# A change to a kernel

A Trainium2 kernel in Tile for eight cores. Each change is traced through the code before it is run; then its result is given, and at the end why.

## The inputs

From the reference program:

~~~python
kernel_name = 'mk_recurrent_d1_jaxref_r8_5989d0'
_drawn_inputs = setup_float32
def setup_float32(seed: int=0):
    np.random.seed(seed)
    _w = jnp.asarray
    def _L0_attn_setup():
        import jax, jax.numpy as jnp
        import numpy as np
        import math
        B, S, DM = (1, 256, 512)
        H, HKV, HD = (32, 8, 128)
        EPS = 1e-06
        NEG_INF = -1e+30
        def _alibi_slopes(n_heads: int) -> np.ndarray:
            start = 2 ** (-2 ** (-(math.log2(n_heads) - 3)))
            return np.array([start * start ** i for i in range(n_heads)], dtype=np.float32)
        def _rmsnorm(t, w):
            tf = t.astype(jnp.float32)
            inv = jax.lax.rsqrt(jnp.mean(tf * tf, axis=-1, keepdims=True) + EPS)
            return (tf * inv * w).astype(t.dtype)
        key = jax.random.key(0)
        ks = jax.random.split(key, 5)
        std = 0.02
        return {'x': jax.random.normal(ks[0], (B, S, DM), dtype=jnp.float32), 'Wq': jax.random.normal(ks[1], (H * HD, DM), dtype=jnp.float32) * std, 'Wk': jax.random.normal(ks[2], (HKV * HD, DM), dtype=jnp.float32) * std, 'Wv': jax.random.normal(ks[3], (HKV * HD, DM), dtype=jnp.float32) * std, 'Wo': jax.random.normal(ks[4], (H * HD, DM), dtype=jnp.float32).T * (std / math.sqrt(2 * 32)), 'q_norm_w': jnp.ones((HD,), dtype=jnp.float32), 'k_norm_w': jnp.ones((HD,), dtype=jnp.float32)}
    _L0_attn_in = _L0_attn_setup()
    def _L0_ffn_setup():
        import jax, jax.numpy as jnp
        import numpy as np
        ALPHA = 32
        R = 16
        SCALING = ALPHA / R
        key = jax.random.key(0)
        k1, k2, k3, k4 = jax.random.split(key, 4)
        B_, S, D = (4, 256, 512)
        H, r, O = (8, R, 512)
        x = jax.random.normal(k1, (B_, S, D), dtype=jnp.float32)
        A = jax.random.normal(k2, (H, r, D), dtype=jnp.float32) * 0.02
        Bm = jax.random.normal(k3, (H, O, r), dtype=jnp.float32) * 0.02
        Wr = jax.random.normal(k4, (H, D), dtype=jnp.float32) * 0.02
        br = jnp.zeros((H,), dtype=jnp.float32)
        return {'x': x, 'A': A, 'B': Bm, 'Wr': Wr, 'br': br}
    _L0_ffn_in = _L0_ffn_setup()
    _d = {'L0_attn_x': _L0_attn_in['x'], 'L0_attn_Wq': _L0_attn_in['Wq'], 'L0_attn_Wk': _L0_attn_in['Wk'], 'L0_attn_Wv': _L0_attn_in['Wv'], 'L0_attn_Wo': _L0_attn_in['Wo'], 'L0_attn_q_norm_w': _L0_attn_in['q_norm_w'], 'L0_attn_k_norm_w': _L0_attn_in['k_norm_w'], 'L0_ffn_A': _L0_ffn_in['A'], 'L0_ffn_B': _L0_ffn_in['B'], 'L0_ffn_Wr': _L0_ffn_in['Wr'], 'L0_ffn_br': _L0_ffn_in['br']}
    _x0 = _d['L0_attn_x']
    _d['L0_attn_x'] = jax.random.normal(jax.random.fold_in(jax.random.key(0), 1), (2, 512, 512), dtype=_x0.dtype)
    del _x0
    return _d
def setup_float32(seed=0):
    import zlib
    import numpy as np
    out = dict(_drawn_inputs(seed))
    spreads = {'L0_attn_q_norm_w': (1.0, 0.6), 'L0_attn_k_norm_w': (1.0, 0.6), 'L0_ffn_br': (0.0, 0.8)}
    factors = {'L0_attn_Wq': 8.0,
     'L0_attn_Wk': 8.0,
     'L0_attn_Wv': 8.0,
     'L0_attn_Wo': 8.0,
     'L0_ffn_A': 8.0,
     'L0_ffn_B': 8.0,
     'L0_ffn_Wr': 8.0}
    for name, (base, spread) in spreads.items():
        noise = np.random.default_rng([zlib.crc32(name.encode()), seed]).standard_normal(out[name].shape)
        drawn = base * np.exp(spread * noise) if base else spread * noise
        out[name] = jnp.asarray(drawn.astype(out[name].dtype))
    for name, factor in factors.items():
        out[name] = (out[name] * factor).astype(out[name].dtype)
    return out
def setup_inputs():
    return {k: jnp.asarray(v).astype(jnp.bfloat16) for k, v in setup_float32(0).items()}
~~~

## The kernel

This version passes the check below.

~~~python
import ml_dtypes
import numpy as np
from concourse import mybir
import concourse.bass as bass
from concourse.libnrt import get_dma_mask_from_physical, logical_to_physical_core_id, PhysicalAddress
BF = mybir.dt.bfloat16
F32 = mybir.dt.float32
AF = mybir.ActivationFunctionType
OP = mybir.AluOpType
AX = mybir.AxisListType
ET = mybir.EngineType
SHIFT = 13.0
GUARD = 68.0 ** 2 / 128.0
ROWMAX = float(np.exp(2.5))
P = 128
def input_shard_spec():
    j = ("core_b", "hbm")
    return {
        "L0_attn_x": ("core_a", None, None),
        "L0_attn_Wq": (j, None),
        "L0_attn_Wk": (j, None),
        "L0_attn_Wv": (j, None),
        "L0_attn_Wo": (None, j),
        "L0_ffn_B": (None, j, None),
    }
def _ranks(arm):
    lg = arm.logical
    base = lg - lg % 8
    return lg % 8, [logical_to_physical_core_id(base + r, arm.node_id_4, trn_type="TRN2") for r in range(8)]
def _engines(src, dst, lo, n):
    m = get_dma_mask_from_physical(src, dst)
    e = [k for k in range(16) if m >> k & 1]
    return sum(1 << k for k in e[lo:lo + n])
class _Plan:
    LAG = 0.13
    def __init__(self, banks):
        self.banks = banks
        self.tasks = {}
    def add(self, name, eng, deps=(), fn=None, take=None, give=(), ready=0.0, extra=0.0):
        opts = eng if isinstance(eng, list) else [eng]
        self.tasks[name] = dict(name=name, opts=opts, deps=tuple(deps), fn=fn, take=take, give=give, ready=ready, extra=extra)
    def solve(self):
        T = self.tasks
        users = {n: [] for n in T}
        for n, t in T.items():
            for d in t["deps"]:
                users[d].append(n)
        rank = {}
        def depth(n):
            if n not in rank:
                t = T[n]
                rank[n] = min(c for _, c in t["opts"]) + t["extra"] + self.LAG + max([depth(u) for u in users[n]], default=0.0)
            return rank[n]
        for n in T:
            depth(n)
        givers = {}
        for n, t in T.items():
            for a in t["give"]:
                givers.setdefault(a, set()).add(n)
        slots = {b: [0.0] * k for b, k in self.banks.items()}
        free, end, used, left, order = {}, {}, {}, set(T), []
        while left:
            cand = []
            for n in left:
                t = T[n]
                if any(d not in end for d in t["deps"]):
                    continue
                base = max([end[d] + self.LAG for d in t["deps"]] + [t["ready"]])
                if t["take"]:
                    if not slots[t["take"]]:
                        continue
                    base = max(base, min(slots[t["take"]]) + self.LAG)
                e, c = min(t["opts"], key=lambda o: max(base, free.get(o[0], 0.0)) + o[1])
                cand.append((max(base, free.get(e, 0.0)), -rank[n], n, e, c))
            assert cand, "no task can start: " + " ".join(sorted(left))
            first = min(c[0] for c in cand)
            best = min(cand)
            same = [c for c in cand if c[3] == best[3] and c[0] <= first + 0.03]
            start, _, n, e, c = min(same, key=lambda c: c[1])
            t = T[n]
            if t["take"]:
                sl = slots[t["take"]]
                sl.remove(min(sl))
                used[n] = t["take"]
            free[e] = start + c
            end[n] = start + c + t["extra"]
            for a in t["give"]:
                givers[a].discard(n)
                if not givers[a]:
                    slots[used[a]].append(max(end[m] for m in T if a in T[m]["give"] and m in end))
            order.append((start, len(order), n, e))
            left.discard(n)
        order.sort()
        self.length = max(end.values())
        return [(n, e) for _, _, n, e in order]
    def issue(self):
        for n, e in self.solve():
            if self.tasks[n]["fn"]:
                self.tasks[n]["fn"](e)
def kernel(tc, ins, outs):
    nc = tc.nc
    out = outs[0]
    x, wq, wk, wv, wo = (ins["L0_attn_" + n] for n in ("x", "Wq", "Wk", "Wv", "Wo"))
    fa, fb, wr, br = (ins["L0_ffn_" + n] for n in ("A", "B", "Wr", "br"))
    qw, kw = ins["L0_attn_q_norm_w"], ins["L0_attn_k_norm_w"]
    pos = np.arange(P)
    rel = pos[None, :] - pos[:, None]
    tab_np = np.zeros((4, P, 2, 4, 4, P), np.float32)
    for c in range(4):
        for i in range(8):
            for d in range(4):
                dd = rel + P * d
                tab_np[c, :, i // 4, d, i % 4, :] = np.where(dd >= 0, np.exp(SHIFT - 2.0 ** (-0.25 * (8 * c + i + 1)) * dd), 0.0)
    tab_t = nc.inline_tensor(tab_np.astype(ml_dtypes.bfloat16), name="decay")
    slope_np = np.zeros((4, P, 8), np.float32)
    for c in range(4):
        for i in range(8):
            slope_np[c, :, i] = 2.0 ** (-0.25 * (8 * c + i + 1)) * P ** 0.5
    slope_t = nc.inline_tensor(slope_np, name="slopes")
    with (
        tc.sbuf_pool(name="cst", bufs=1) as cst,
        tc.sbuf_pool(name="wrk", bufs=4) as wrk,
        tc.sbuf_pool(name="wk8", bufs=8) as wk8,
        tc.sbuf_pool(name="wk2", bufs=2) as wk2,
        tc.sbuf_pool(name="wk20", bufs=12) as wk20,
        tc.psum_pool(name="psR", bufs=2) as psR,
        tc.psum_pool(name="psS", bufs=2) as psS,
        tc.psum_pool(name="psT", bufs=2) as psT,
        tc.psum_pool(name="psV", bufs=2) as psV,
    ):
        xt = cst.tile([P, 4, 512], BF, name="xt")
        xv = x[0].rearrange("(t p) d -> p t d", p=P)
        nc.sync.dma_start(out=xt[:, 0:1, :], in_=xv[:, 0:1, :])
        nc.scalar.dma_start(out=xt[:, 1:2, :], in_=xv[:, 1:2, :])
        nc.sync.dma_start(out=xt[:, 2:3, :], in_=xv[:, 2:3, :])
        nc.scalar.dma_start(out=xt[:, 3:4, :], in_=xv[:, 3:4, :])
        nc.scalar.preload_act_table_set("natural_log_exp_and_others")
        wkn = cst.tile([P, 2, 512], BF, name="wkn")
        nc.sync.dma_start(out=wkn[:], in_=wk[:, :].rearrange("(g p) d -> p g d", p=P))
        wqn = [cst.tile([P, 2, 512], BF, name=f"wqn{i}") for i in range(4)]
        wqv = wq[:, :].rearrange("(i g p) d -> i p g d", i=4, p=P)
        wvn = cst.tile([P, 2, 512], BF, name="wvn")
        qk_w = cst.tile([P, 2], BF, name="qk_w")
        nc.sync.dma_start(out=wqn[0][:], in_=wqv[0])
        nc.sync.dma_start(out=qk_w[:, 0:1], in_=qw[:].rearrange("(p o) -> p o", o=1))
        nc.sync.dma_start(out=qk_w[:, 1:2], in_=kw[:].rearrange("(p o) -> p o", o=1))
        nc.sync.dma_start(out=wqn[1][:], in_=wqv[1])
        nc.sync.dma_start(out=wvn[:], in_=wv[:, :].rearrange("(g p) d -> p g d", p=P))
        pid = nc.sync.partition_id()
        nc.sync.dma_start(out=wqn[2][:], in_=wqv[2])
        dtab = [cst.tile([P, 4, 4, P], BF, name=f"dtab{g}") for g in range(2)]
        tabv = tab_t[bass.ds(pid % 4, 1)].rearrange("o p g d h q -> g (o p) d h q")
        nc.sync.dma_start(out=wqn[3][:], in_=wqv[3])
        nc.sync.dma_start(out=dtab[0][:], in_=tabv[0])
        fan = cst.tile([P, 512], BF, name="fan")
        nc.sync.dma_start(out=fan[:], in_=fa[:, :, :].rearrange("h r d -> (h r) d"))
        wrn = cst.tile([8, 512], BF, name="wrn")
        nc.sync.dma_start(out=wrn[:], in_=wr[:, :])
        brt = cst.tile([P, 8], BF, name="brt")
        nc.sync.dma_start(out=brt[:], in_=br[:].partition_broadcast(P))
        fbn = cst.tile([P, 8, 16], BF, name="fbn")
        nc.sync.dma_start(out=fbn[:], in_=fb[:, :, :].rearrange("h o r -> o h r"))
        won = [cst.tile([P, 2, 1024], BF, name=f"won{i}") for i in range(2)]
        wov = wo[:, :].rearrange("(i g p) d -> i p g d", i=2, p=P)
        for i in range(2):
            nc.sync.dma_start(out=won[i][:], in_=wov[i])
        nc.sync.dma_start(out=dtab[1][:], in_=tabv[1])
        xs = cst.tile([P, 4, P], BF, name="xs")
        nc.sync.dma_start(out=xs[:], in_=xv[:, :, bass.ds((pid % 4) * P, P)])
        slope = cst.tile([P, 8], F32, name="slope")
        nc.sync.dma_start(out=slope[:], in_=slope_t[bass.ds(pid % 4, 1)].rearrange("o p i -> (o p) i"))
        ones = cst.tile([P, P], BF, name="ones")
        nc.vector.memset(ones[:], 1.0)
        warm = cst.tile([P, 512], BF, name="warm")
        nc.vector.memset(warm[:], 0.0)
        epsq = cst.tile([P, 3], F32, name="epsq")
        nc.vector.memset(epsq[:, 0:1], 1e-6)
        nc.vector.memset(epsq[:, 1:2], 1e-5)
        nc.vector.memset(epsq[:, 2:3], P * 1e-6)
        hot = cst.tile([P, 16], BF, name="hot")
        nc.vector.memset(hot[:], 0.0)
        nc.vector.memset(hot[:, 0:16:5], 1.0)
        ident = cst.tile([P, P], BF, name="ident")
        nc.gpsimd.affine_select(out=ident[:], in_=ones[:], pattern=[[1, P]], compare_op=OP.is_equal, fill=0.0, base=0, channel_multiplier=-1)
        vt = cst.tile([P, 4, 2, 129], BF, name="vt")
        nc.gpsimd.memset(vt[:, :, :, 128:129], 1.0)
        wqk = cst.tile([P, 1], F32, name="wqk")
        nc.gpsimd.tensor_tensor(wqk[:], qk_w[:, 0:1], qk_w[:, 1:2], OP.mult)
        wab = cst.tile([P, 1], F32, name="wab")
        gd = cst.tile([P, 2], BF, name="gd")
        nc.gpsimd.memset(gd[:, 0:1], 1.0)
        big = cst.tile([P, 4, 2, 512], BF, name="big")
        recv = cst.tile([P, 4, 4, P], BF, name="recv")
        def warm_up(n):
            for i in range(n):
                ps = psV.tile([P, 512], F32, name="psv")
                nc.tensor.matmul(ps[:], lhsT=ones[:], rhs=warm[:], start=True, stop=True)
        plan = _Plan({"R": 2, "S": 2, "V": 2, "T": 2})
        add = plan.add
        pool = {"R": (psR, "psr"), "S": (psS, "pss"), "V": (psV, "psv"), "T": (psT, "pst")}
        eng = {"dve": nc.vector, "pool": nc.gpsimd}
        bank = {}
        def take(name, tag, shape, dt):
            p, nm = pool[tag]
            bank[name] = p.tile(shape, dt, name=nm)
            return bank[name]
        def copy(e, dst, src):
            if e == "act":
                nc.scalar.copy(dst, src)
            else:
                eng[e].tensor_copy(dst, src)
        EV512 = [("dve", 0.35), ("act", 0.5)]
        EV1024 = [("dve", 0.61), ("act", 0.92)]
        EVF = [("dve", 0.61), ("act", 0.49)]
        st = cst.tile([P, 4, 6], F32, name="st")
        mv = cst.tile([P, 4, 2], F32, name="mv")
        rstd = cst.tile([P, 4], F32, name="rstd")
        xn = cst.tile([P, 4, 512], BF, name="xn")
        xnT = cst.tile([P, 4, 512], BF, name="xnT")
        def ln(t):
            r = rstd[:, t:t + 1]
            def stats(e):
                nc.vector.bn_stats(out=st[:, t, :], in_=xt[:, t, :])
                nc.vector.bn_aggr(out=mv[:, t, :], in_=st[:, t, :])
            def rs(e):
                nc.scalar.activation(out=r, in_=mv[:, t, 1:2], func=AF.Ln, bias=epsq[:, 1:2])
                nc.scalar.activation(out=r, in_=r, func=AF.Exp, scale=-0.5)
            def norm(e):
                nc.vector.tensor_scalar(xn[:, t, :], xt[:, t, :], mv[:, t, 0:1], r, OP.subtract, OP.mult)
            def tr(e):
                ps = take(f"xT{t}", "R", [P, 4, P], BF)
                for c in range(4):
                    nc.tensor.transpose(ps[:, c, :], xn[:, t, c * P:(c + 1) * P], ident[:])
            add(f"st{t}", ("dve", 0.75), fn=stats, ready=2.4 + 0.4 * t)
            add(f"rs{t}", ("act", 0.42), [f"st{t}"], rs)
            add(f"xn{t}", ("dve", 0.33), [f"rs{t}"], norm)
            add(f"xT{t}", ("pe", 0.4), [f"xn{t}"], tr, take="R")
            add(f"xc{t}", EV512, [f"xT{t}"], lambda e: copy(e, xnT[:, :, t * P:(t + 1) * P], bank[f"xT{t}"][:]), give=[f"xT{t}"])
        for t in range(4):
            ln(t)
        XC = [f"xc{t}" for t in range(4)]
        wT = {}
        def weight(nm, nat, ready):
            wT[nm] = cst.tile([P, 2, 4, P], BF, name="wT" + nm)
            def tr(e):
                ps = take("wt" + nm, "T", [P, 2, 4, P], BF)
                for g in range(2):
                    for c in range(4):
                        nc.tensor.transpose(ps[:, g, c, :], nat[:, g, c * P:(c + 1) * P], ident[:])
            add("wt" + nm, ("pe", 0.55), [], tr, take="T", ready=ready)
            add("we" + nm, EV1024, ["wt" + nm], lambda e: copy(e, wT[nm][:], bank["wt" + nm][:]), give=["wt" + nm])
        weight("k", wkn, 4.4)
        weight("q0", wqn[0], 5.2)
        weight("q1", wqn[1], 6.0)
        weight("v", wvn, 6.8)
        weight("q2", wqn[2], 7.6)
        weight("q3", wqn[3], 8.4)
        def project(name, wt, g):
            ps = take(name, "R", [P, 512], F32)
            for c in range(4):
                nc.tensor.matmul(ps[:], lhsT=wt[:, g, c, :], rhs=xnT[:, c, :], start=(c == 0), stop=(c == 3))
        kT = cst.tile([P, 2, 512], BF, name="kT")
        ksq = cst.tile([P, 2, 512], BF, name="ksq")
        ksc = cst.tile([P, 8], F32, name="ksc")
        kmn = cst.tile([P, 1], F32, name="kmn")
        kbad = cst.tile([P, 1], BF, name="kbad")
        flag = cst.tile([P, 1], F32, name="flag")
        rcs = cst.tile([P, 8, 4, 1], F32, name="rcs")
        def guard_row(e):
            nc.vector.tensor_tensor(wab[:], wqk[:], wqk[:], OP.mult)
            nc.vector.tensor_scalar(gd[:, 1:2], wab[:], -1.0, GUARD, OP.mult, OP.add)
        add("gd", ("dve", 0.2), [], guard_row, ready=6.0)
        def key(g):
            add(f"kp{g}", ("pe", 1.07), XC + ["wek"], lambda e: project(f"kp{g}", wT["k"], g), take="R")
            add(f"ksq{g}", ("act", 0.49), [f"kp{g}"], lambda e: nc.scalar.activation(out=ksq[:, g, :], in_=bank[f"kp{g}"][:], func=AF.Square), give=[f"kp{g}"])
            add(f"kT{g}", ("dve", 0.66), [f"kp{g}"], lambda e: nc.vector.tensor_scalar(kT[:, g, :], bank[f"kp{g}"][:], wqk[:], None, OP.mult), give=[f"kp{g}"])
        key(0)
        key(1)
        def k_sums(e):
            pk = take("ks", "S", [P, 8, 2], F32)
            for g in range(2):
                for kb in range(4):
                    nc.tensor.matmul(pk[:, 4 * g + kb, :], lhsT=ksq[:, g, kb * P:(kb + 1) * P], rhs=gd[:], start=True, stop=True)
        def k_scale(e):
            nc.scalar.activation(out=ksc[:], in_=bank["ks"][:, :, 0], func=AF.Ln, scale=1.0, bias=epsq[:, 2:3])
            nc.scalar.activation(out=ksc[:], in_=ksc[:], func=AF.Exp, scale=-0.5)
        def k_bad(e):
            nc.vector.tensor_reduce(kmn[:], bank["ks"][:, :, 1], AX.X, OP.min)
            nc.vector.tensor_scalar(kbad[:], kmn[:], 0.0, None, OP.is_lt)
        def k_count(e):
            nc.tensor.matmul(take("kc", "S", [P, 1], F32)[:], lhsT=ones[:], rhs=kbad[:], start=True, stop=True)
        def k_flag(e):
            nc.vector.tensor_scalar(flag[:], bank["kc"][:], 0.5, None, OP.is_lt)
            nc.vector.tensor_scalar(ksc[:], ksc[:], flag[:], None, OP.mult)
        add("ks", ("pe", 0.25), ["ksq0", "ksq1", "gd"], k_sums, take="S")
        add("kl", ("act", 0.35), ["ks"], k_scale, give=["ks"])
        add("kb", ("dve", 0.3), ["ks"], k_bad, give=["ks"])
        add("kc", ("pe", 0.06), ["kb"], k_count, take="S")
        add("kf", ("dve", 0.3), ["kc", "kl"], k_flag, give=["kc"])
        qT = [cst.tile([P, 4, 512], BF, name=f"qT{g}") for g in range(2)]
        qraw = [cst.tile([P, 4, 512], BF, name=f"qraw{g}") for g in range(2)]
        ivb = [cst.tile([P, 4, 512], F32, name=f"ivb{g}") for g in range(2)]
        iv = [cst.tile([4, 512], F32, name=f"iv{g}") for g in range(2)]
        sqs = {}
        def query(i):
            g, h = i // 4, i % 4
            raw = qraw[g][:, h, :]
            w = f"q{i // 2}"
            def square(e):
                sqs[i] = wk8.tile([P, 512], BF, name="sq")
                eng[e].tensor_tensor(sqs[i][:], raw, raw, OP.mult)
            def qsum(e):
                ps = take(f"qm{4 * g}", "T", [P, 512], F32) if h == 0 else bank[f"qm{4 * g}"]
                nc.tensor.matmul(ps[0:4, :], lhsT=hot[:, 4 * h:4 * h + 4], rhs=sqs[i][:], start=(h == 0), stop=(h == 3))
            add(f"qp{i}", ("pe", 1.07), XC + ["we" + w], lambda e: project(f"qp{i}", wT[w], i % 2), take="R")
            add(f"qc{i}", EVF, [f"qp{i}"], lambda e: copy(e, raw, bank[f"qp{i}"][:]), give=[f"qp{i}"])
            add(f"qs{i}", [("dve", 0.35), ("pool", 1.13)], [f"qc{i}"], square)
            add(f"qm{i}", ("pe", 0.27), [f"qs{i}"] + ([f"qm{i - 1}"] if h else []), qsum, take=None if h else "T")
            add(f"qd{i}", ("sp", 0.75), [f"qn{g}"], lambda e: nc.sync.dma_start(out=ivb[g][:, h, :], in_=iv[g][h:h + 1, :].unsqueeze(1).to_broadcast([1, P, 512])), extra=1.7)
            add(f"qx{i}", ("dve", 0.61), [f"qd{i}"], lambda e: nc.vector.tensor_tensor(qT[g][:, h, :], raw, ivb[g][:, h, :], OP.mult))
        def qnorm(g):
            def fn(e):
                nc.scalar.activation(out=iv[g][:], in_=bank[f"qm{4 * g}"][0:4, :], func=AF.Ln, scale=1.0 / P, bias=epsq[0:4, 0:1])
                nc.scalar.activation(out=iv[g][:], in_=iv[g][:], func=AF.Exp, scale=-0.5)
            add(f"qn{g}", ("act", 1.15), [f"qm{4 * g + 3}"], fn, give=[f"qm{4 * g}"])
        for g in range(2):
            for i in range(4 * g, 4 * g + 4):
                query(i)
            qnorm(g)
        def value(h):
            def fn(e):
                ps = take(f"vp{h}", "R", [P, 2, 2, P], F32)
                for t in range(2):
                    for c in range(4):
                        nc.tensor.matmul(ps[:, t, :, :], lhsT=xnT[:, c, (2 * h + t) * P:(2 * h + t + 1) * P], rhs=wT["v"][:, :, c, :], start=(c == 0), stop=(c == 3))
            add(f"vp{h}", ("pe", 1.1), [f"xc{2 * h}", f"xc{2 * h + 1}", "wev"], fn, take="R")
            add(f"vc{h}", EVF, [f"vp{h}"], lambda e: copy(e, vt[:, 2 * h:2 * h + 2, :, 0:128], bank[f"vp{h}"][:]), give=[f"vp{h}"])
        value(0)
        value(1)
        art = cst.tile([P, 4, 136], BF, name="art")
        fbT = cst.tile([P, P], BF, name="fbT")
        low = cst.tile([P, 4, 136], F32, name="low")
        lg = cst.tile([P, 4, 8], F32, name="lg")
        mx = cst.tile([P, 4], F32, name="mx")
        sm = cst.tile([P, 4], F32, name="sm")
        ls = cst.tile([P, 4, P], BF, name="ls")
        lsT = cst.tile([P, 4, P], BF, name="lsT")
        sg = cst.tile([P, 4, P], F32, name="sg")
        gate = cst.tile([P, 4, P], F32, name="gate")
        def f_w1(e):
            ps = take("fw1", "T", [P, 4, 136], BF)
            for c in range(4):
                nc.tensor.transpose(ps[:, c, 0:128], fan[:, c * P:(c + 1) * P], ident[:])
                nc.tensor.transpose(ps[:, c, 128:136], wrn[:, c * P:(c + 1) * P], ident[0:8, 0:8])
        def f_w2(e):
            nc.tensor.transpose(take("fw2", "T", [P, P], BF)[:], fbn[:].rearrange("p h r -> p (h r)"), ident[:])
        def f_low(h):
            def fn(e):
                ps = take(f"fl{h}", "R", [P, 2, 136], F32)
                for t in range(2):
                    for c in range(4):
                        nc.tensor.matmul(ps[:, t, :], lhsT=xnT[:, c, (2 * h + t) * P:(2 * h + t + 1) * P], rhs=art[:, c, :], start=(c == 0), stop=(c == 3))
            add(f"fl{h}", ("pe", 0.6), XC + ["fw1c"], fn, take="R")
            add(f"flc{h}", [("dve", 0.35), ("act", 0.3)], [f"fl{h}"], lambda e: copy(e, low[:, 2 * h:2 * h + 2, :], bank[f"fl{h}"][:]), give=[f"fl{h}"])
        def f_r1(e):
            nc.vector.tensor_tensor(lg[:], low[:, :, 128:136], brt[:].unsqueeze(1).to_broadcast([P, 4, 8]), OP.add)
            nc.vector.tensor_reduce(mx[:], lg[:], AX.X, OP.max)
            nc.vector.tensor_tensor(lg[:], lg[:], mx[:].unsqueeze(2).to_broadcast([P, 4, 8]), OP.subtract)
        def f_r3(e):
            nc.vector.tensor_reduce(sm[:], lg[:], AX.X, OP.add)
            nc.vector.reciprocal(sm[:], sm[:])
            nc.vector.tensor_tensor(lg[:], lg[:], sm[:].unsqueeze(2).to_broadcast([P, 4, 8]), OP.mult)
        def f_r4(e):
            for t in range(4):
                nc.gpsimd.tensor_tensor(ls[:, t, :].rearrange("p (h r) -> p h r", h=8), low[:, t, 0:128].rearrange("p (h r) -> p h r", h=8), lg[:, t, :].unsqueeze(2).to_broadcast([P, 8, 16]), OP.mult)
        def f_s(e):
            ps = take("fs", "T", [P, 4, P], BF)
            for t in range(4):
                nc.tensor.transpose(ps[:, t, :], ls[:, t, :], ident[:])
        def f_g(e):
            ps = take("fg", "R", [P, 4, P], F32)
            for t in range(4):
                nc.tensor.matmul(ps[:, t, :], lhsT=lsT[:, t, :], rhs=fbT[:], start=True, stop=True)
        def f_g2(e):
            nc.scalar.activation(out=sg[:], in_=sg[:], func=AF.Exp)
            nc.scalar.activation(out=sg[:], in_=sg[:], func=AF.Ln, bias=1.0)
            nc.scalar.activation(out=sg[:], in_=sg[:], func=AF.Exp, scale=-1.0)
        add("fw1", ("pe", 0.35), [], f_w1, take="T", ready=11.5)
        add("fw1c", EV512, ["fw1"], lambda e: copy(e, art[:], bank["fw1"][:]), give=["fw1"])
        add("fw2", ("pe", 0.07), [], f_w2, take="T", ready=12.5)
        add("fw2c", [("dve", 0.14), ("act", 0.2)], ["fw2"], lambda e: copy(e, fbT[:], bank["fw2"][:]), give=["fw2"])
        f_low(0)
        f_low(1)
        add("fr1", ("dve", 0.6), ["flc0", "flc1"], f_r1)
        add("fr2", ("act", 0.15), ["fr1"], lambda e: nc.scalar.activation(out=lg[:], in_=lg[:], func=AF.Exp))
        add("fr3", ("dve", 0.6), ["fr2"], f_r3)
        add("fr4", ("pool", 1.45), ["fr3"], f_r4)
        add("fs", ("pe", 0.27), ["fr4"], f_s, take="T")
        add("fsc", EV512, ["fs"], lambda e: copy(e, lsT[:], bank["fs"][:]), give=["fs"])
        add("fg", ("pe", 0.27), ["fsc", "fw2c"], f_g, take="R")
        add("fg1", ("dve", 0.61), ["fg"], lambda e: nc.vector.tensor_scalar(sg[:], bank["fg"][:], -16.0, 40.0, OP.mult, OP.min))
        add("fg2", ("act", 1.6), ["fg1"], f_g2)
        add("fg3", ("dve", 0.66), ["fg2"], lambda e: nc.vector.scalar_tensor_tensor(gate[:], bank["fg"][:], 16.0, sg[:], OP.mult, OP.mult), give=["fg"])
        woT = cst.tile([P, 8, 512], BF, name="woT")
        def wo_t(hh):
            def fn(e):
                ps = take(f"wo{hh}", "T", [P, 2, 4, P], BF)
                for h in range(2):
                    for o in range(4):
                        col = (2 * hh + h) * P
                        nc.tensor.transpose(ps[:, h, o, :], won[o // 2][:, o % 2, col:col + P], ident[:])
            add(f"wo{hh}", ("pe", 0.55), [], fn, take="T", ready=15.5)
            add(f"woc{hh}", EV1024, [f"wo{hh}"], lambda e: copy(e, woT[:, 2 * hh:2 * hh + 2, :], bank[f"wo{hh}"][:].rearrange("p h o q -> p h (o q)")), give=[f"wo{hh}"])
        for hh in range(4):
            wo_t(hh)
        attnT = [cst.tile([P, 8, P], BF, name=f"attnT{qb}") for qb in range(4)]
        pes, pds, ans = {}, {}, {}
        def tile_of(g, qb, kb):
            u, n = f"{g}{qb}", f"{g}{qb}{kb}"
            def sc(e):
                ps = take("s" + n, "S", [P, 4, P], F32)
                nc.tensor.matmul(ps[:], lhsT=kT[:, g, kb * P:(kb + 1) * P], rhs=qT[g][:, :, qb * P:(qb + 1) * P], start=True, stop=True)
            def ex(e):
                pes[n] = wk8.tile([P, 4, P], BF, name="pe")
                nc.scalar.activation(out=pes[n][:], in_=bank["s" + n][:], func=AF.Exp, scale=ksc[:, 4 * g + kb:4 * g + kb + 1])
            def mul(e):
                pds[n] = wk20.tile([P, 4, P], BF, name="pd")
                eng[e].tensor_tensor(pds[n][:], pes[n][:], dtab[g][:, qb - kb, :, :], OP.mult)
            def av(i):
                def fn(e):
                    a = take(f"a{i}{u}0", "V", [P, 2, 129], F32) if kb == 0 else bank[f"a{i}{u}0"]
                    for h in range(2):
                        nc.tensor.matmul(a[:, h, :], lhsT=pds[n][:, 2 * i + h, :], rhs=vt[:, kb, g, :], start=(kb == 0 and h == 0), stop=(kb == qb and h == 1))
                return fn
            add("s" + n, ("pe", 0.27), [f"qx{4 * g + h}" for h in range(4)] + [f"kT{g}"], sc, take="S")
            add("e" + n, ("act", 0.58), ["s" + n, "kf"], ex, give=["s" + n])
            add("m" + n, [("dve", 0.35), ("pool", 1.13)], ["e" + n], mul, ready=10.5 if g == 0 else 17.0)
            for i in range(2):
                add(f"a{i}{n}", ("pe", 0.14), ["m" + n, "vc0", "vc1"] + ([f"a{i}{u}{kb - 1}"] if kb else []), av(i), take=None if kb else "V")
        def unit(g, qb):
            u = f"{g}{qb}"
            def norm(i):
                def fn(e):
                    if u not in ans:
                        ans[u] = wk8.tile([P, 4, P], BF, name="an")
                    a = bank[f"a{i}{u}0"]
                    rc = rcs[:, 4 * g + qb, 2 * i:2 * i + 2, :]
                    nc.vector.reciprocal(rc, a[:, :, 128:129])
                    nc.vector.tensor_tensor(ans[u][:, 2 * i:2 * i + 2, :], a[:, :, 0:128], rc.to_broadcast([P, 2, P]), OP.mult)
                return fn
            def tr(e):
                pt = take("t" + u, "T", [P, 4, P], BF)
                for h in range(4):
                    nc.tensor.transpose(pt[:, h, :], ans[u][:, h, :], ident[:])
            for kb in range(qb + 1):
                tile_of(g, qb, kb)
            for i in range(2):
                add(f"n{i}{u}", ("dve", 0.48), [f"a{i}{u}{qb}"], norm(i), give=[f"a{i}{u}0"])
            add("t" + u, ("pe", 0.27), ["n0" + u, "n1" + u], tr, take="T")
            add("c" + u, EV512, ["t" + u], lambda e: copy(e, attnT[qb][:, 4 * g:4 * g + 4, :], bank["t" + u][:]), give=["t" + u])
        for g in range(2):
            for qb in (3, 2, 1, 0):
                unit(g, qb)
        def o_proj(qb):
            take(f"o{qb}", "R", [P, 512], F32)
            o_mm(qb)
        def o_mm(qb):
            po = bank[f"o{qb}"]
            for h in range(8):
                nc.tensor.matmul(po[:], lhsT=attnT[qb][:, h, :], rhs=woT[:, h, :], start=(h == 0), stop=(h == 7))
        def evac(qb):
            part = wrk.tile([P, 512], BF, name="part")
            nc.scalar.copy(part[:], bank[f"o{qb}"][:])
            return part
        for qb in (3, 2):
            add(f"o{qb}", ("pe", 2.1), ["c0%d" % qb, "c1%d" % qb] + [f"woc{i}" for i in range(4)], lambda e, qb=qb: o_proj(qb), take="R")
        def scatter(cc, qb, part):
            for arm in tc.SwitchCoreId([ET.Pool], n=512):
                r, ph = _ranks(arm)
                b, j = r // 4, r % 4
                ts = []
                for o in range(4):
                    pa = PhysicalAddress.from_phys(ph[4 * b + o])
                    ts.append(bass.RemoteDMATransfer(
                        dma_engine_mask=_engines(ph[r], ph[4 * b + o], 4 * o, 4),
                        srcs=[part[:, o * P:(o + 1) * P]],
                        dsts=[bass.Dst(recv[:, qb, j, :], rid=pa.rid, pnc=pa.pnc, write_sem=cc.sems[qb].sem)]))
                cc.remote_dma_fused(ts)
        def gather(cc, qb):
            cc.wait_inc(cc.sems[qb], 16, acquire=[recv[:, qb, :, :]])
            f0 = wrk.tile([P, 2, P], F32, name="f0")
            nc.vector.tensor_tensor(f0[:], recv[:, qb, 0:2, :], recv[:, qb, 2:4, :], OP.add)
            f1 = wrk.tile([P, P], F32, name="f1")
            nc.vector.tensor_tensor(f1[:], f0[:, 0, :], f0[:, 1, :], OP.add)
            nc.vector.tensor_tensor(f1[:], f1[:], gate[:, qb, :], OP.mult)
            fin = wrk.tile([P, P], BF, name="fin")
            nc.vector.tensor_tensor(fin[:], f1[:], xs[:, qb, :], OP.add)
            s_ga = cc.sems[4 + qb]
            for arm in tc.SwitchCoreId([ET.Pool], n=512):
                r, ph = _ranks(arm)
                b, j = r // 4, r % 4
                pa = PhysicalAddress.from_phys(ph[0])
                cc.remote_dma_fused([bass.RemoteDMATransfer(
                    dma_engine_mask=_engines(ph[r], ph[0], 0, 8),
                    srcs=[fin[:]],
                    dsts=[bass.Dst(big[:, qb, b, j * P:(j + 1) * P], rid=pa.rid, pnc=pa.pnc, write_sem=s_ga.sem)])])
            for arm in tc.SwitchCoreId([ET.Pool, ET.SP], n=512):
                if arm.logical % 8 == 0:
                    cc.wait_inc(s_ga, 64, acquire=[big[:, qb, :, :]])
                    nc.sync.dma_start(out=out[:, qb * P:(qb + 1) * P, :].rearrange("b p d -> p b d"), in_=big[:, qb, :, :])
        gm = cst.tile([P, 1], F32, name="gm")
        gbad = cst.tile([P, 1], BF, name="gbad")
        redo = cst.tile([P, 1], mybir.dt.int32, name="redo")
        def g_rows(e):
            nc.vector.tensor_reduce(gm[:], rcs[:].rearrange("p a b c -> p (a b c)"), AX.X, OP.max)
            nc.vector.tensor_scalar(gbad[:], gm[:], ROWMAX, None, OP.is_gt)
        def g_count(e):
            nc.tensor.matmul(take("gc", "S", [P, 1], F32)[:], lhsT=ones[:], rhs=gbad[:], start=True, stop=True)
        def g_redo(e):
            nc.vector.tensor_scalar(redo[:], bank["gc"][:], flag[:], -0.5, OP.subtract, OP.is_gt)
        add("gr", ("dve", 0.25), [f"n{i}{g}{qb}" for i in range(2) for g in range(2) for qb in range(4)], g_rows)
        add("gc", ("pe", 0.06), ["gr"], g_count, take="S")
        add("gi", ("dve", 0.15), ["gc"], g_redo, give=["gc"])
        def exact():
            inv = float(P) ** -0.5
            kn = wk2.tile([P, 2, 512], BF, name="kn")
            for g in range(2):
                ss = psS.tile([P, 512], F32, name="pss")
                nc.tensor.matmul(ss[:], lhsT=ones[:], rhs=ksq[:, g, :], start=True, stop=True)
                kv = wk2.tile([P, 512], F32, name="kv")
                nc.scalar.activation(out=kv[:], in_=ss[:], func=AF.Ln, scale=1.0 / P, bias=epsq[:, 0:1])
                nc.scalar.activation(out=kv[:], in_=kv[:], func=AF.Exp, scale=-0.5)
                nc.vector.tensor_tensor(kn[:, g, :], kT[:, g, :], kv[:], OP.mult)
            rel = wk2.tile([P, 512], F32, name="rel")
            nc.gpsimd.iota(rel[:], pattern=[[1, 512]], base=0, channel_multiplier=-1, allow_small_or_imprecise_dtypes=True)
            mask = wk2.tile([P, P], F32, name="mask")
            nc.gpsimd.memset(mask[:], 0.0)
            nc.gpsimd.affine_select(out=mask[:], in_=mask[:], pattern=[[-1, P]], compare_op=OP.is_ge, fill=-1.0e30, base=0, channel_multiplier=1)
            for qb in (3, 2, 1, 0):
                n = (qb + 1) * P
                for h in range(8):
                    g = h // 4
                    ps = psS.tile([P, 512], F32, name="pss")
                    nc.tensor.matmul(ps[:, 0:n], lhsT=qT[g][:, h % 4, qb * P:n], rhs=kn[:, g, 0:n], start=True, stop=True)
                    t = wk2.tile([P, 512], F32, name="t")
                    nc.vector.scalar_tensor_tensor(t[:, 0:n], rel[:, 0:n], slope[:, h:h + 1], ps[:, 0:n], OP.mult, OP.add)
                    nc.vector.tensor_tensor(t[:, qb * P:n], t[:, qb * P:n], mask[:], OP.add)
                    mx1 = wk2.tile([P, 3], F32, name="mx1")
                    nc.vector.tensor_reduce(mx1[:, 0:1], t[:, 0:n], AX.X, OP.max)
                    nc.vector.tensor_scalar(mx1[:, 0:1], mx1[:, 0:1], -inv, None, OP.mult)
                    p = wk2.tile([P, 512], BF, name="p")
                    nc.scalar.activation(out=p[:, 0:n], in_=t[:, 0:n], func=AF.Exp, scale=inv, bias=mx1[:, 0:1], accum_out=mx1[:, 1:2])
                    nc.vector.reciprocal(mx1[:, 2:3], mx1[:, 1:2])
                    nc.vector.tensor_scalar(p[:, 0:n], p[:, 0:n], mx1[:, 2:3], None, OP.mult)
                    pt = psT.tile([P, 4, P], BF, name="pst")
                    for kb in range(qb + 1):
                        nc.tensor.transpose(pt[:, kb, :], p[:, kb * P:(kb + 1) * P], ident[:])
                    pT = wk2.tile([P, 4, P], BF, name="pT")
                    nc.vector.tensor_copy(pT[:, 0:qb + 1, :], pt[:, 0:qb + 1, :])
                    o = psV.tile([P, P], F32, name="psv")
                    for kb in range(qb + 1):
                        nc.tensor.matmul(o[:], lhsT=vt[:, kb, g, 0:128], rhs=pT[:, kb, :], start=(kb == 0), stop=(kb == qb))
                    nc.scalar.copy(attnT[qb][:, h, :], o[:])
            for qb in (3, 2):
                o_mm(qb)
        ALL = {ET.Activation, ET.DVE, ET.PE, ET.Pool, ET.SP}
        with tc.manual_schedule(engines=ALL):
            warm_up(6)
            plan.issue()
        run = nc.values_load(redo[0:1, 0:1], engines=[ET.PE, ET.Activation, ET.DVE, ET.Pool], min_val=0, max_val=1)
        with tc.If(run > 0):
            exact()
        with tc.collective(replica_groups=[list(range(8))], shared_outs=[recv[:], big[:]], sems=8) as cc:
            scatter(cc, 3, evac(3))
            scatter(cc, 2, evac(2))
            o_proj(1)
            gather(cc, 3)
            scatter(cc, 1, evac(1))
            o_proj(0)
            gather(cc, 2)
            scatter(cc, 0, evac(0))
            gather(cc, 1)
            gather(cc, 0)
~~~

## The check

Each version is built for the chip and then run in the instruction-level simulator with its race detector on. The run must end, and the outputs must be finite and agree with the reference within bounds. A version can fail by a data race, a semaphore race, a deadlock, NaN or inf, wrong values, a read of memory that it has not written, or a refusal by the build. The simulator fills memory that was never written with NaN and refuses most reads of bytes that still belong to an earlier tile. Tile gives a tile its slot at its first write; tiles of one tag take their slots in the order in which the code first writes them, while other ready work may be reordered; a deadlock over slots is found when the kernel is built.

## Change 1, to the kernel above

~~~diff
--- before.py
+++ after.py
@@ -195,7 +195,7 @@
             for i in range(n):
                 ps = psV.tile([P, 512], F32, name="psv")
                 nc.tensor.matmul(ps[:], lhsT=ones[:], rhs=warm[:], start=True, stop=True)
-        plan = _Plan({"R": 2, "S": 2, "V": 2, "T": 2})
+        plan = _Plan({"R": 2, "S": 2, "V": 2, "T": 2, "D": 12, "E": 8})
         add = plan.add
         pool = {"R": (psR, "psr"), "S": (psS, "pss"), "V": (psV, "psv"), "T": (psT, "pst")}
         eng = {"dve": nc.vector, "pool": nc.gpsimd}
@@ -414,7 +414,7 @@
         for hh in range(4):
             wo_t(hh)
         attnT = [cst.tile([P, 8, P], BF, name=f"attnT{qb}") for qb in range(4)]
-        pes, pds, ans = {}, {}, {}
+        pes, pds, ans, chain = {}, {}, {}, []
         def tile_of(g, qb, kb):
             u, n = f"{g}{qb}", f"{g}{qb}{kb}"
             def sc(e):
@@ -432,11 +432,12 @@
                     for h in range(2):
                         nc.tensor.matmul(a[:, h, :], lhsT=pds[n][:, 2 * i + h, :], rhs=vt[:, kb, g, :], start=(kb == 0 and h == 0), stop=(kb == qb and h == 1))
                 return fn
-            add("s" + n, ("pe", 0.27), [f"qx{4 * g + h}" for h in range(4)] + [f"kT{g}"], sc, take="S")
-            add("e" + n, ("act", 0.58), ["s" + n, "kf"], ex, give=["s" + n])
-            add("m" + n, [("dve", 0.35), ("pool", 1.13)], ["e" + n], mul, ready=10.5 if g == 0 else 17.0)
+            add("s" + n, ("pe", 0.27), [f"qx{4 * g + h}" for h in range(4)] + [f"kT{g}"] + ["kf"] + chain[-1:], sc, take="S")
+            chain.append("s" + n)
+            add("e" + n, ("act", 0.58), ["s" + n, "kf"], ex, take="E", give=["s" + n])
+            add("m" + n, [("dve", 0.35), ("pool", 1.13)], ["e" + n], mul, take="D", give=["e" + n], ready=10.5 if g == 0 else 17.0)
             for i in range(2):
-                add(f"a{i}{n}", ("pe", 0.14), ["m" + n, "vc0", "vc1"] + ([f"a{i}{u}{kb - 1}"] if kb else []), av(i), take=None if kb else "V")
+                add(f"a{i}{n}", ("pe", 0.14), ["m" + n, "vc0", "vc1"] + ([f"a{i}{u}{kb - 1}"] if kb else []), av(i), take=None if kb else "V", give=["m" + n])
         def unit(g, qb):
             u = f"{g}{qb}"
             def norm(i):
@@ -462,7 +463,7 @@
             for qb in (3, 2, 1, 0):
                 unit(g, qb)
         def o_proj(qb):
-            take(f"o{qb}", "R", [P, 512], F32)
+            take(f"o{qb}", "R" if qb > 1 else "V", [P, 512], F32)
             o_mm(qb)
         def o_mm(qb):
             po = bank[f"o{qb}"]
@@ -470,10 +471,10 @@
                 nc.tensor.matmul(po[:], lhsT=attnT[qb][:, h, :], rhs=woT[:, h, :], start=(h == 0), stop=(h == 7))
         def evac(qb):
             part = wrk.tile([P, 512], BF, name="part")
-            nc.scalar.copy(part[:], bank[f"o{qb}"][:])
+            copy("act" if qb % 2 else "dve", part[:], bank[f"o{qb}"][:])
             return part
-        for qb in (3, 2):
-            add(f"o{qb}", ("pe", 2.1), ["c0%d" % qb, "c1%d" % qb] + [f"woc{i}" for i in range(4)], lambda e, qb=qb: o_proj(qb), take="R")
+        for qb in (3, 2, 1, 0):
+            add(f"o{qb}", ("pe", 2.1), ["c0%d" % qb, "c1%d" % qb] + [f"woc{i}" for i in range(4)], lambda e, qb=qb: o_proj(qb), take="R" if qb > 1 else "V")
         def scatter(cc, qb, part):
             for arm in tc.SwitchCoreId([ET.Pool], n=512):
                 r, ph = _ranks(arm)
@@ -485,7 +486,8 @@
                         dma_engine_mask=_engines(ph[r], ph[4 * b + o], 4 * o, 4),
                         srcs=[part[:, o * P:(o + 1) * P]],
                         dsts=[bass.Dst(recv[:, qb, j, :], rid=pa.rid, pnc=pa.pnc, write_sem=cc.sems[qb].sem)]))
-                cc.remote_dma_fused(ts)
+                cc.remote_dma_fused(ts, local_sem=cc.sems[8])
+                cc.wait_inc(cc.sems[8], 16, acquire_for_writing=[part[:]])
         def gather(cc, qb):
             cc.wait_inc(cc.sems[qb], 16, acquire=[recv[:, qb, :, :]])
             f0 = wrk.tile([P, 2, P], F32, name="f0")
@@ -503,7 +505,8 @@
                 cc.remote_dma_fused([bass.RemoteDMATransfer(
                     dma_engine_mask=_engines(ph[r], ph[0], 0, 8),
                     srcs=[fin[:]],
-                    dsts=[bass.Dst(big[:, qb, b, j * P:(j + 1) * P], rid=pa.rid, pnc=pa.pnc, write_sem=s_ga.sem)])])
+                    dsts=[bass.Dst(big[:, qb, b, j * P:(j + 1) * P], rid=pa.rid, pnc=pa.pnc, write_sem=s_ga.sem)])], local_sem=cc.sems[8])
+                cc.wait_inc(cc.sems[8], 8, acquire_for_writing=[fin[:]], block_collective=(qb == 0))
             for arm in tc.SwitchCoreId([ET.Pool, ET.SP], n=512):
                 if arm.logical % 8 == 0:
                     cc.wait_inc(s_ga, 64, acquire=[big[:, qb, :, :]])
@@ -557,11 +560,11 @@
                         nc.tensor.transpose(pt[:, kb, :], p[:, kb * P:(kb + 1) * P], ident[:])
                     pT = wk2.tile([P, 4, P], BF, name="pT")
                     nc.vector.tensor_copy(pT[:, 0:qb + 1, :], pt[:, 0:qb + 1, :])
-                    o = psV.tile([P, P], F32, name="psv")
+                    o = psT.tile([P, P], F32, name="pst")
                     for kb in range(qb + 1):
                         nc.tensor.matmul(o[:], lhsT=vt[:, kb, g, 0:128], rhs=pT[:, kb, :], start=(kb == 0), stop=(kb == qb))
                     nc.scalar.copy(attnT[qb][:, h, :], o[:])
-            for qb in (3, 2):
+            for qb in (3, 2, 1, 0):
                 o_mm(qb)
         ALL = {ET.Activation, ET.DVE, ET.PE, ET.Pool, ET.SP}
         with tc.manual_schedule(engines=ALL):
@@ -570,14 +573,8 @@
         run = nc.values_load(redo[0:1, 0:1], engines=[ET.PE, ET.Activation, ET.DVE, ET.Pool], min_val=0, max_val=1)
         with tc.If(run > 0):
             exact()
-        with tc.collective(replica_groups=[list(range(8))], shared_outs=[recv[:], big[:]], sems=8) as cc:
-            scatter(cc, 3, evac(3))
-            scatter(cc, 2, evac(2))
-            o_proj(1)
-            gather(cc, 3)
-            scatter(cc, 1, evac(1))
-            o_proj(0)
-            gather(cc, 2)
-            scatter(cc, 0, evac(0))
-            gather(cc, 1)
-            gather(cc, 0)
+        with tc.collective(replica_groups=[list(range(8))], shared_outs=[recv[:], big[:]], sems=9) as cc:
+            for qb in (3, 2, 1, 0):
+                scatter(cc, qb, evac(qb))
+            for qb in (3, 2, 1, 0):
+                gather(cc, qb)
~~~

### Trace

1. The hunks in order.
 - `_Plan` banks gain "D": 12 and "E": 8.
 - A list `chain` is created.
 - `s` tasks gain dependencies on `kf` and the previous `s`; `e` takes E; `m` takes D and gives back its `e`; each `a` gives back its `m`.
 - `o_proj` takes "V" for qb 1 and 0.
 - `evac` alternates ScalarE and VectorE.
 - `o1` and `o0` become plan tasks.
 - `scatter` and the first arm of `gather` name `local_sem=cc.sems[8]` and wait on it for 16 or 8.
 - `exact` puts its `o` in psT under "pst" and reruns `o_mm` for all four qb.
 - The collective has 9 semaphores, four scatters, then four gathers.

2. Are D and E true to the pools? `pes` comes from `wk8` (bufs=8, tag "pe") and `pds` from `wk20` (bufs=12, tag "pd"). "sq" and "an" are other tags of wk8. E counts 8 and D counts 12, so the model equals the real slot counts. Neither tag is in `pool`, but `take()` is never called with "E" or "D"; `ex` and `mul` call the pools themselves. No KeyError.

3. Token accounting in `solve`. `used["e"+n]` is "E" when `e` is placed, and `m` gives it back. `used["m"+n]` is "D"; its givers are `a0n` and `a1n`, and the slot returns only when both are placed. `e` still gives `s` to S. `n{i}{u}` still gives `a{i}{u}0` to V. Each returned name was taken earlier by a dependency. A taker starts at least LAG after the slot's end time, so its givers sort before it in `order.sort()`. The issue order never puts a tile's first write ahead of the instructions that release the slot the model gave it.

4. Can `solve` stop at its assertion through D? There are 20 score tiles: 4+3+2+1 per group, so 10 per group. A lock needs both V slots held by units whose remaining `m` cannot get D, with D filled by `m` tasks whose `a` tasks need V. With unit 03 holding both V slots and m033 left behind, the rest of group 0 can fill only 6 of 12, so six of group 1 would have to overtake m033. The chain orders `s`, group-1 `m` has `ready=17.0` against 10.5, and VectorE takes 0.35 per `m` against 0.58 per `e` on ScalarE. In group 1 the other tiles number 9, also below 12, once group 0 is drained. E locks only if its 8 holders cannot get D; the same counts close it.

5. S: `s000` is not a name in use; the first unit is `03`, so the chain runs s030, s031, s032, s033, s020 and on to s100. `ks` and `kc` also take S. Every `s` now depends on `kf`, after `kc` was taken, and `kl`, `kb`, `kf` release. No score can hold S against `kc`. `gc` takes S after all `n`. No cycle: `kf` depends only on keys and `gd`.

6. R and V at the end. R: `o3` and `o2` never give back, so all other R takers must precede. The last is `fg`, with inputs from readiness 11.5 and a chain of about 7; `o2` needs `c12`, behind group-1 products that are not ready before 17 and chained scores. V: `o1` needs `c11` and `o0` needs `c10`. When `o1` holds one V slot, unit 10 can still run `a0100`, `n010`, then `a1100`, `n110` through the other. A stop needs `o0` placed while unit 03, 02, 13 or 12 lacks V; the score chain puts these units before 10, and their first `a` tasks rank above those of unit 10. The exact times are not computable in full by hand, so a small doubt remains.

7. V memory: `o1` is [128, 512] F32 = 2048 bytes, one bank, like the warm-up's psv tile. The first of its eight matmuls has `start=(h == 0)`; the older `a` tile in that bank was read by both instructions of `norm` before its release. By the Trainium skill's page on PSUM, a first matmul clears the bits of the whole bank on the written quadrants; no other open group shares that bank. Operands: `attnT[qb]` is filled by `c0qb` and `c1qb`, `woT` by the four `woc`; all are dependencies.

8. `exact` after the plan. Both V slots are live in o1 and o0 and both R slots in o3 and o2. Would a psv tile there wait for ever? The new line is `o = psT.tile([P, P], F32, name="pst")`, so it takes T. T's plan users (`wt`, `qm`, `fw`, `fs`, `wo`, `t`) all have readers that release them. Per h: `pt` takes a slot, `tensor_copy` to `pT` frees it; `o` takes the other, `nc.scalar.copy` frees it. The next `pt` needs the slot of the previous `pt`. No loop. [128,128] F32 is 512 bytes per partition and [128,4,128] bf16 is 1024; each is within a bank.

9. `exact` values: every qb's `attnT` is rewritten for h 0 to 7, and now all four `o_mm` rerun. That matters, since o1 and o0 were computed before the branch; `for qb in (3, 2, 1, 0):` closes the case of stale o1 and o0. Each rerun restarts with start true on the same tile.

10. `evac`: qb 3 and 1 on ScalarE, 2 and 0 on VectorE. VectorE may read fp32 PSUM and write bf16 to SBUF. The four read four different banks, so the two engines do not meet in a bank. `part` is in `wrk` with 4 slots and four uses. `copy("dve", ...)` resolves through `eng["dve"]`.

11. Local counts. A scatter sends four transfers with masks `4 * o, 4`, four engines each. Each receiver waits for 16 from four senders, so a transfer counts 4; 4 × 4 = 16 locally. A gather's transfer uses 8 engines; core 0 waits for 64 from eight senders, so one counts 8, and the local wait is 8. The totals on sems[8] are 16, 32, 48, 64, then 72, 80, 88, 96 under an incremental wait. How `wait_inc` keeps its base is not printed.

12. Can different DMAs meet one wait on sems[8]? The page on DMA warns of two DMAs in flight sharing a semaphore. Here the wait sits in the same arm directly after the DMA, and names `part` or `fin` for writing, which the DMA reads. The Pool queue holds the next block's DMA behind that wait. Only one DMA is in flight on it at a time. Index 8 exists with `sems=9`; 0–3 and 4–7 keep their users. What `block_collective=False` changes is not printed; the last, qb 0, sets it true, and Pool passes the earlier waits first.

13. Cross-core hang? A scatter's local wait depends on its own DMA, not on any receiver's `wait_inc`. All four scatters precede all gathers on every core. Core 0's Pool stops at `wait_inc(s_ga, 64)` for qb 3; the other cores' sends for qb 3 need only `recv[:, 3]` from scatters that core 0 has already sent. No circle. Writes go to `recv[:, qb, j, :]` and `big[:, qb, b, ...]`, disjoint for each qb and sender.

14. Weighing. No certain fault was found. The riskiest new access is the o1/o0 write into V across the branch, closed by moving `exact`'s `o` to psT and by the four-way `o_mm`. The remaining risks, in order: the planner stopping or a slot deadlock at build, then a semaphore complaint on sems[8]. The forecast is that the version passes.

Verdict before the run: it passes the check (chance of passing: 75 in 100).

### Result

The version passed the check.

## Why change 1 passed

A near version deadlocked:

~~~text
concourse.bass_interp.DeadlockException: Deadlock detected!
Tile pd_685 (needed by I-686, InstTensorTensor from kernel.py::428) is waiting for a slot of tag 'pd' (without tag= or offset=, a tile's tag is its name) of pool 'wk20' (bufs=12); all of that tag's slots are held by pd_589, pd_598, pd_613, pd_622, pd_633, pd_639, pd_645, pd_653, pd_661, pd_667, pd_673, pd_679.
If the tiles on a line above must be live at the same time, raise bufs= for their tag or give some of them another tag.
Core 0, ins I-691, InstMatmult from kernel.py::433 deadlocked waiting for instruction I-686, InstTensorTensor from kernel.py::428 to complete in instruction I-691
[cut]
~~~

From that version to this one (the hunks that bear on the fault; one other is left out):

~~~diff
--- before.py
+++ after.py
@@ -196,5 +196,5 @@
                 ps = psV.tile([P, 512], F32, name="psv")
                 nc.tensor.matmul(ps[:], lhsT=ones[:], rhs=warm[:], start=True, stop=True)
-        plan = _Plan({"R": 2, "S": 2, "V": 2, "T": 2})
+        plan = _Plan({"R": 2, "S": 2, "V": 2, "T": 2, "D": 12, "E": 8})
         add = plan.add
         pool = {"R": (psR, "psr"), "S": (psS, "pss"), "V": (psV, "psv"), "T": (psT, "pst")}
@@ -415,5 +415,5 @@
             wo_t(hh)
         attnT = [cst.tile([P, 8, P], BF, name=f"attnT{qb}") for qb in range(4)]
-        pes, pds, ans = {}, {}, {}
+        pes, pds, ans, chain = {}, {}, {}, []
         def tile_of(g, qb, kb):
             u, n = f"{g}{qb}", f"{g}{qb}{kb}"
@@ -433,9 +433,10 @@
                         nc.tensor.matmul(a[:, h, :], lhsT=pds[n][:, 2 * i + h, :], rhs=vt[:, kb, g, :], start=(kb == 0 and h == 0), stop=(kb == qb and h == 1))
                 return fn
-            add("s" + n, ("pe", 0.27), [f"qx{4 * g + h}" for h in range(4)] + [f"kT{g}"], sc, take="S")
-            add("e" + n, ("act", 0.58), ["s" + n, "kf"], ex, give=["s" + n])
-            add("m" + n, [("dve", 0.35), ("pool", 1.13)], ["e" + n], mul, ready=10.5 if g == 0 else 17.0)
+            add("s" + n, ("pe", 0.27), [f"qx{4 * g + h}" for h in range(4)] + [f"kT{g}"] + ["kf"] + chain[-1:], sc, take="S")
+            chain.append("s" + n)
+            add("e" + n, ("act", 0.58), ["s" + n, "kf"], ex, take="E", give=["s" + n])
+            add("m" + n, [("dve", 0.35), ("pool", 1.13)], ["e" + n], mul, take="D", give=["e" + n], ready=10.5 if g == 0 else 17.0)
             for i in range(2):
-                add(f"a{i}{n}", ("pe", 0.14), ["m" + n, "vc0", "vc1"] + ([f"a{i}{u}{kb - 1}"] if kb else []), av(i), take=None if kb else "V")
+                add(f"a{i}{n}", ("pe", 0.14), ["m" + n, "vc0", "vc1"] + ([f"a{i}{u}{kb - 1}"] if kb else []), av(i), take=None if kb else "V", give=["m" + n])
         def unit(g, qb):
             u = f"{g}{qb}"
~~~

The weakest place is the tag `pd`: `wk20` has 12 slots for 20 score tiles, and `manual_schedule` runs each engine in the planner's order. The near version's planner did not count that pool. Its message names I-686, the `mul` at kernel.py::428, waiting for a slot while twelve `pd` tiles hold all of them, and I-691, a matmul of `av`, waiting for I-686. The holders' own matmuls then likely stand behind I-691 on the TensorE queue; the message does not name them.

`"D": 12` with `take="D"` on `m` and `give=["m" + n]` on both `a` tasks makes `solve`, once twelve products are held, start another only after an earlier tile's matmuls are placed; `"E": 8` does the same for `pe`. `chain[-1:]` keeps score tiles in unit order.

The rule is in the code and the message: a fixed order must never need more slots of a tag at once than its pool has. The first kernel has the same uncounted `pd` pool; likely its order was safe because `o1` and `o0` were not tasks, so they did not raise the rank of the qb 1 and 0 units (no run isolates this, and the near version's `o` tasks are not printed).

The change of `o` to `psT` prevents a second likely stall, since `o1` and `o0` hold both V slots when `exact` begins; no message shows it. The near version's deadlock is a build one, so nothing reached a chip.

The trace in hindsight. Steps 2 to 4 decided it: they match D and E to the pools and trace their release.

Step 5: "`s000` is not a name in use" is false; `unit(0, 0)` makes it, between s011 and s130.

Step 12: "The Pool queue holds the next block's DMA behind that wait. Only one DMA is in flight" is false: by default `wait_inc` executes nothing. Safety comes from four `part` and four `fin` tiles in four slots each, never rewritten; only qb 0 waits on Pool, so "Pool passes the earlier waits first" is false too.

Step 13: "Core 0's Pool stops at `wait_inc(s_ga, 64)`" is false likewise: the output DMA that reads `big` waits for that count. The clause after it is false for cores 4 to 7: a scatter stays within its four cores (`4 * b + o`), so their `recv[:, 3]` is filled by cores 4 to 7 and not by core 0.

Step 6 overstates "all other R takers must precede": they must precede only the second of `o3` and `o2`, since the other R slot serves them until then. Step 6 also rested on estimated times and step 11 left `wait_inc`'s base open; the pass shows that the planner finishes and, since every announced count is waited for by the kernel's end, that the counts are met in the simulator. Step 14 called the V tiles the riskiest access; it put a slot deadlock first among the remaining risks, but did not name the `pd` slots that the near run broke on.

To carry over. When tasks are added to a hand-planned schedule, check that the planner counts every rotating pool whose tiles are written and released inside the plan, with the pool's real slot number and every last reader as a giver.
